# A change to a kernel

A Trainium2 kernel in raw Bass. Each change is traced through the code before it is run; then its result is given, and at the end why.

## The inputs

The reference program's inputs, by name, type and shape:

~~~text
dense_ctx: float32 [1024, 16]
ids: int32 [1024, 32]
tbl_0: float32 [12500, 16]
tbl_1: float32 [125000, 16]
tbl_2: float32 [12500, 16]
tbl_3: float32 [12500, 16]
tbl_4: float32 [1000, 16]
tbl_5: float32 [1250, 16]
tbl_6: float32 [1250, 16]
tbl_7: float32 [1250, 16]
tbl_8: float32 [125000, 16]
tbl_9: float32 [1250, 16]
tbl_10: float32 [1250, 16]
tbl_11: float32 [1250, 16]
tbl_12: float32 [1000, 16]
tbl_13: float32 [1000, 16]
tbl_14: float32 [12500, 16]
tbl_15: float32 [1000, 16]
tbl_16: float32 [1000, 16]
tbl_17: float32 [125000, 16]
tbl_18: float32 [1000, 16]
tbl_19: float32 [1000, 16]
tbl_20: float32 [12500, 16]
tbl_21: float32 [12500, 16]
tbl_22: float32 [1250, 16]
tbl_23: float32 [1250, 16]
tbl_24: float32 [1000, 16]
tbl_25: float32 [12500, 16]
tbl_26: float32 [125000, 16]
tbl_27: float32 [12500, 16]
tbl_28: float32 [12500, 16]
tbl_29: float32 [1000, 16]
tbl_30: float32 [1000, 16]
tbl_31: float32 [125000, 16]
W_top1: float32 [208, 512]
b_top1: float32 [512]
W_top2: float32 [512, 256]
b_top2: float32 [256]
W_top3: float32 [256, 1]
L0_rec_W0: float32 [32, 32, 64]
L0_rec_W1: float32 [32, 64, 64]
L0_rec_W2: float32 [32, 64, 64]
~~~

## The kernel

This version passes the check below.

~~~python
from contextlib import ExitStack
import concourse.bass as bass
from concourse import mybir
F32 = mybir.dt.float32
I32 = mybir.dt.int32
ALU = mybir.AluOpType
ACT = mybir.ActivationFunctionType
AX_X = mybir.AxisListType.X
P = 128
BATCH = 1024
FIELDS = 32
DIM = 16
HK = 64
LAYERS = 3
THREADS = 2
ROWS = 32
COLS = ROWS * DIM
UNITS = BATCH // (THREADS * ROWS)
TILES = BATCH // P
STEPS = FIELDS // 2
B_GATHER = P // FIELDS
GATHERS = ROWS // B_GATHER
Q = P // FIELDS
Q_APART = STEPS // 2
KEPT = 2 * FIELDS + Q_APART
BLOCK = 4
BLOCKS = STEPS // BLOCK
FIRST_STEP = {1: 0, 2: 2 * BLOCK}
DOUBLES = STEPS // 2
AHEAD = 2
SUM_TILES = 4
L0_STEPS = SUM_TILES + 1
DVE_RING = 10
WARM_UP = 16
UNIT_SLOTS = 2 * STEPS + L0_STEPS
DELTA = 16
L2_SLOT = STEPS + L0_STEPS
LEAD = 5
H1, H2 = 512, 256
REST = HK + DIM
MLP_CHUNKS = ((0, 512), (512, 384), (896, 128))
MLP_PARTS = [(layer, j) for layer, width in ((1, H1), (2, H2)) for j in range(width // P)] + [(3, 0)]
MLP_LOADS = 16 * 6
def begin(c, j):
    return DELTA * c + UNIT_SLOTS * j
def sum_slot(c, j):
    if j < 0:
        return begin(c, 0) - 6
    return begin(c, j) + (4 if j > 0 else (20, 10)[c])
def l0_slot(c, j):
    if j < 0:
        return begin(c, 0) - L0_STEPS
    return begin(c, j) + (26 if (c, j) == (0, 0) else STEPS)
def evac0_slot(c, j):
    if j < 0:
        return begin(c, 0) - 0.2
    return begin(c, j) + (32 if (c, j) == (0, 0) else 29)
def pool_doubles(c, j, layer):
    if j == 0 and layer == 1:
        return ()
    if j + AHEAD >= UNITS:
        return {1: (3, 6), 2: (3, 7)}[layer]
    return {1: (6,), 2: ((3, 7), (5,))[c]}[layer]
def by_pool(c, j, layer, i):
    return i // 2 in pool_doubles(c, j, layer)
def dve_positions(c, j, layer):
    return [i for i in range(STEPS) if not by_pool(c, j, layer, i)]
def dve_before(c, j, layer, i=0):
    whole = sum(len(dve_positions(c, n, l)) for n in range(j) for l in (1, 2))
    if layer == 2:
        whole += len(dve_positions(c, j, 1))
    return whole + sum(n < i for n in dve_positions(c, j, layer))
def pool_before(c, j, layer, i=0):
    whole = sum(len(pool_doubles(c, n, l)) for n in range(j) for l in (1, 2))
    if layer == 2:
        whole += len(pool_doubles(c, j, 1))
    return whole + sum(2 * d < i for d in pool_doubles(c, j, layer))
def dve_groups(c, j, layer):
    return [(i, 2) for i in range(0, STEPS, 2) if not by_pool(c, j, layer, i)]
def in_order(works):
    return [work[1:] for work in sorted(works, key=lambda work: work[0])]
def units():
    return [(c, j) for j in range(UNITS) for c in range(THREADS)]
def pe_order():
    works = []
    for c, j in [(c, -1) for c in range(THREADS)] + units():
        at = begin(c, j)
        if j >= 0:
            works += [(at + i, "step", c, j, 1, i) for i in range(STEPS)]
            works += [(at + L2_SLOT + i, "step", c, j, 2, i) for i in range(STEPS)]
        if j + 1 < UNITS:
            works.append((sum_slot(c, j) + 0.5, "sums", c, j + 1, 0, 0))
            works += [(l0_slot(c, j) + i, "layer0", c, j + 1, 0, i) for i in range(L0_STEPS)]
    for n, first in enumerate((begin(0, UNITS - 1) + STEPS, begin(1, UNITS - 1) + STEPS, begin(1, UNITS) + 1)):
        works += [(first + 1.5 * i + 0.7, "mlp", n, i, 0, 0) for i in range(len(MLP_PARTS))]
    return in_order(works)
def z_slot(layer, tile):
    j = 2 * tile + 1
    return {0: evac0_slot(1, j - 1) + 4, 1: begin(1, j) + STEPS + 5, 2: begin(1, j + 1) + 2}[layer]
def act_order():
    works = []
    for c, j in [(c, -1) for c in range(THREADS)] + units():
        at = begin(c, j)
        if j >= 0:
            works.append((at + STEPS, "finish", 1, c, j))
            works.append((at + UNIT_SLOTS, "finish", 2, c, j))
        if j + 1 < UNITS:
            works.append((sum_slot(c, j) + 1.5, "squares", 0, c, j + 1))
            works.append((evac0_slot(c, j), "finish", 0, c, j + 1))
    works += [(z_slot(layer, tile) + 1, "place", layer, tile, 0) for layer in range(LAYERS) for tile in range(TILES)]
    for n, first in enumerate((begin(0, UNITS - 1) + STEPS, begin(1, UNITS - 1) + STEPS, begin(1, UNITS) + 3.5)):
        works += [(first + 1.5 * i + 1.7, "mlp", n, i, 0) for i in range(len(MLP_PARTS))]
    return in_order(works)
def dve_order():
    works = []
    for c, j in units():
        at = begin(c, j)
        works += [(at + i - LEAD, "product", c, j, 1, i, width) for i, width in dve_groups(c, j, 1)]
        works += [(max(at + L2_SLOT + i - LEAD, at + STEPS + 2.5 + i / 100), "product", c, j, 2, i, width)
                  for i, width in dve_groups(c, j, 2)]
    works += [(z_slot(layer, tile), "sum", layer, tile, 0, 0, 0) for layer in range(LAYERS) for tile in range(TILES)]
    return in_order(works)
def pool_order():
    works = []
    for c, j in units():
        at = begin(c, j)
        works += [(at + 2 * d - 5, "product", c, j, 1, d) for d in pool_doubles(c, j, 1)]
        works += [(at + max(L2_SLOT + 2 * d - 5, 20), "product", c, j, 2, d) for d in pool_doubles(c, j, 2)]
        if j + AHEAD < UNITS:
            works += [(at - 3 + 3.7 * e, "gather", c, j + AHEAD, 0, e) for e in range(GATHERS)]
    return in_order(works)
def sp_order():
    works = []
    for c, j in units():
        at = begin(c, j)
        if j + 1 < UNITS:
            works.append((at + 22, "block", c, j + 1, 2))
            works.append((at + 26, "block", c, j + 1, 3))
        if j + 2 < UNITS:
            works.append((at + 28, "stage", c, j + 2, 0))
            works.append((at + 30, "block", c, j + 2, 0))
            works.append((at + 34, "block", c, j + 2, 1))
    works.append((begin(1, UNITS - 2) + UNIT_SLOTS, "mlp", 0, 0, 0))
    return in_order(works)
def cin_tower(nc, dense_ctx, ids, base, table, w_top1, b_top1, w_top2, b_top2, w_top3,
              w0_ab, w0_ba, w0_diag, in_pair, of_field, w1, w2, ident, out):
    with ExitStack() as ctx:
        def sb(name, shape, dt=F32):
            return ctx.enter_context(nc.sbuf_tensor(name, shape, dt))
        def psum(name, shape):
            return ctx.enter_context(nc.psum_tensor(name, shape, F32))
        def sem(name):
            return ctx.enter_context(nc.semaphore(name))
        def sems(name):
            return [sem(f"{name}{c}") for c in range(THREADS)]
        x0_rows = nc.dram_tensor("x0_rows", (THREADS * UNITS * KEPT, COLS), F32, kind="Internal").ap()
        x0_wide = sb("x0_wide", [P, THREADS, 6, BLOCK * COLS])
        dve_ring = sb("dve_ring", [P, THREADS, DVE_RING, COLS])
        pool_ring = sb("pool_ring", [P, THREADS, 2, COLS])
        gathered = sb("gathered", [P, THREADS, 2, GATHERS * DIM])
        pair_squares = sb("pair_squares", [P, THREADS, SUM_TILES, COLS])
        own_squares = sb("own_squares", [P, THREADS, COLS])
        x_sb = sb("x_sb", [P, 2, THREADS, COLS])
        layer_out = sb("layer_out", [P, LAYERS, 2, COLS])
        z_half = sb("z_half", [P, LAYERS, 2, ROWS])
        features = sb("features", [P, 2, BATCH])
        w0_sb = sb("w0_sb", [P, SUM_TILES, HK])
        w0d_sb = sb("w0d_sb", [P, HK])
        in_pair_sb = sb("in_pair_sb", [P, P])
        w_sb = [sb(f"w_sb{l}", [P, STEPS, HK]) for l in (1, 2)]
        ident_sb = sb("ident_sb", [P, P])
        idx = sb("idx", [P, THREADS * UNITS, GATHERS], I32)
        base_sb = sb("base_sb", [P, GATHERS], I32)
        acc = [psum(f"acc{i}", [P, COLS]) for i in range(2)]
        sums_ps = psum("sums_ps", [P, 2, COLS])
        x_ps = psum("x_ps", [P, 4, COLS])
        BANK = {(2, 0): 0, (1, 1): 1, (2, 1): 2, (1, 0): 3}
        w0b_sb = pool_ring[:, 0, 0, 0:SUM_TILES * HK].rearrange("p (t k) -> p t k", k=HK)
        of_field_sb = pool_ring[:, 0, 1, :].rearrange("p (t n) -> p t n", n=P)
        dense = pool_ring[:, 1, 0, 0:TILES * DIM].rearrange("p (t f) -> p t f", f=DIM)
        free0 = x0_wide[:, 0, 0:2, :].rearrange("p a n -> p (a n)")
        taken = [0]
        def mlp(n, rows=P):
            taken[0] += n
            return free0[0:rows, taken[0] - n:taken[0]]
        wt1 = mlp(2 * H1).rearrange("p (c j) -> p c j", c=2)
        wt2 = mlp(H1 // P * H2).rearrange("p (c j) -> p c j", j=H2)
        wt3 = mlp(H2 // P)
        b1 = mlp(H1 // P)
        b2 = mlp(H2 // P)
        y_sb = mlp(BATCH, 1)
        h1 = x0_wide[:, 1, 0:2, :].rearrange("p a (c n) -> p (a c) n", n=BATCH)
        h2 = pair_squares[:, 0].rearrange("p (c s) n -> p c (s n)", c=H2 // P)
        mlp_banks = [sums_ps[:, 0, :], sums_ps[:, 1, :], x_ps[:, BANK[1, 0], :]]
        weights = sem("weights")
        weights_b = sem("weights_b")
        w0_added = sem("w0_added")
        w0_halved = sem("w0_halved")
        w0_summed = sem("w0_summed")
        idx_loaded = sem("idx_loaded")
        idx_made = sem("idx_made")
        rows_gathered = [sems(f"rows_gathered{h}_") for h in range(2)]
        x0_staged = sems("x0_staged")
        near_loaded = sems("near_loaded")
        x0_loaded = [sems(f"x0_loaded{i}_") for i in range(6)]
        sums_made = sem("sums_made")
        squares_made = sem("squares_made")
        dve_made = sems("dve_made")
        dve_used = sems("dve_used")
        pool_made = sems("pool_made")
        pool_used = sems("pool_used")
        layer0_done = sems("layer0_done")
        x_ps_made = {l: sems(f"x_ps_made{l}_") for l in (1, 2)}
        x_sb_made = {l: sems(f"x_sb_made{l}_") for l in (1, 2)}
        out_made = [sems(f"out_made{l}_") for l in range(LAYERS)]
        z_half_made = [sem(f"z_half_made{l}") for l in range(LAYERS)]
        z_made = [sem(f"z_made{l}") for l in range(LAYERS)]
        dense_loaded = sem("dense_loaded")
        mlp_loaded = sem("mlp_loaded")
        dense_turned = sem("dense_turned")
        dense_made = sem("dense_made")
        mlp_done = sem("mlp_done")
        hidden_made = sem("hidden_made")
        y_written = sem("y_written")
        def block_slot(j, block):
            return 2 * (j % 2) + block if block < 2 else 2 + block
        def block_loads(j, block):
            return 16 * (j + 1 if block >= 2 else j // 2 + 1)
        def wait_block(eng, c, j, block):
            eng.wait_ge(x0_loaded[block_slot(j, block)][c], block_loads(j, block))
        def wait_first_step(eng, c, j):
            eng.wait_ge(near_loaded[c], 16 * (j + 1))
        def wait_layer(eng, layer, c, j):
            if layer == 0:
                eng.wait_ge(layer0_done[c], j + 1)
            elif by_pool(c, j, layer, STEPS - 1):
                eng.wait_ge(pool_used[c], pool_before(c, j, layer, STEPS))
            else:
                eng.wait_ge(dve_used[c], dve_before(c, j, layer, STEPS))
        def step_at(layer, i):
            return (FIRST_STEP[layer] + i) % STEPS
        def x0_step(c, j, layer, i, width=1):
            t = step_at(layer, i)
            return x0_wide[:, c, block_slot(j, t // BLOCK), (t % BLOCK) * COLS:(t % BLOCK + width) * COLS]
        def sum_number(c, j):
            return THREADS * j + c
        def sum_banks(c, j):
            if (c, j) == (1, 0):
                return BANK[1, 1]
            return BANK[2, 0] if c == 0 and j != 1 else BANK[2, 1]
        def out_half(c):
            return slice(c * HK, (c + 1) * HK)
        def mlp_number(n, i):
            return len(MLP_PARTS) * n + i
        block = ctx.enter_context(nc.Block())
        @block.sync
        def _(sp):
            def rows_of(c, j):
                return x0_rows[(THREADS * j + c) * KEPT:(THREADS * j + c + 1) * KEPT, :]
            def stage(c, j):
                sp.wait_ge(rows_gathered[j % 2][c], 16 * GATHERS * (j // 2 + 1))
                rows, wide = rows_of(c, j), GATHERS * DIM
                sp.dma_start(bass.AP(rows.tensor, rows.offset, [[wide, P], [FIELDS * COLS, 2], [1, wide]]),
                             gathered[:, c, j % 2, :].unsqueeze(1).broadcast_to([P, 2, wide])).then_inc(x0_staged[c], 16)
                again = Q_APART * B_GATHER
                sp.dma_start(bass.AP(rows.tensor, rows.offset + 2 * FIELDS * COLS, [[wide, again], [1, wide]]),
                             gathered[0:again, c, j % 2, :]).then_inc(x0_staged[c], 16)
            def load_steps(c, j, t, n, done):
                rows = rows_of(c, j)
                src = bass.AP(rows.tensor, rows.offset + t * COLS,
                              [[COLS, FIELDS], [Q_APART * COLS, Q], [1, n * COLS]])
                sp.dma_start(x0_step(c, j, 1, t, n), src).then_inc(done, 16)
            def load_block(c, j, blk):
                if blk == 0:
                    load_steps(c, j, 0, 1, near_loaded[c])
                    load_steps(c, j, 1, BLOCK - 1, x0_loaded[block_slot(j, 0)][c])
                else:
                    load_steps(c, j, blk * BLOCK, BLOCK, x0_loaded[block_slot(j, blk)][c])
            def block_read(c, j, blk):
                last = (BLOCK * blk - FIRST_STEP[2]) % STEPS + BLOCK
                sp.wait_ge(dve_made[c], dve_before(c, j, 2, last))
                if pool_before(c, j, 2, last):
                    sp.wait_ge(pool_made[c], pool_before(c, j, 2, last))
            sp.dma_start(idx[:], ids).then_inc(idx_loaded, 16)
            sp.dma_start(base_sb[:], base).then_inc(idx_loaded, 16)
            sp.dma_start(dense, dense_ctx.rearrange("(t p) f -> p t f", p=P)).then_inc(dense_loaded, 16)
            sp.dma_start(ident_sb[:], ident).then_inc(weights, 16)
            sp.dma_start(w0_sb[:], w0_ab).then_inc(weights_b, 16)
            sp.dma_start(w0b_sb, w0_ba).then_inc(weights_b, 16)
            sp.dma_start(of_field_sb, of_field).then_inc(weights, 16)
            sp.dma_start(w0d_sb[:], w0_diag).then_inc(weights, 16)
            sp.dma_start(in_pair_sb[:], in_pair).then_inc(weights, 16)
            sp.dma_start(w_sb[0][:], w1).then_inc(weights, 16)
            sp.dma_start(w_sb[1][:], w2).then_inc(weights, 16)
            for j in range(2):
                for c in range(THREADS):
                    stage(c, j)
                    sp.wait_ge(x0_staged[c], 32 * (j + 1))
                    for blk in range(BLOCKS if j == 0 else 2):
                        load_block(c, j, blk)
            for work, c, j, blk in in_order_of_sp:
                if work == "stage":
                    stage(c, j)
                elif work == "block":
                    if blk < 2:
                        block_read(c, j - 2, blk)
                        if blk == 0:
                            sp.wait_ge(x0_staged[c], 32 * (j + 1))
                    else:
                        block_read(c, j - 1, blk)
                    load_block(c, j, blk)
                else:
                    for thread in range(THREADS):
                        block_read(thread, UNITS - 2, 1)
                    sp.dma_start(wt1[:, 0, :], w_top1[0:P, :]).then_inc(mlp_loaded, 16)
                    sp.dma_start(wt1[0:REST, 1, :], w_top1[P:, :]).then_inc(mlp_loaded, 16)
                    sp.dma_start(wt2, w_top2.rearrange("(c p) j -> p c j", p=P)).then_inc(mlp_loaded, 16)
                    sp.dma_start(wt3, w_top3).then_inc(mlp_loaded, 16)
                    sp.dma_start(b1, b_top1).then_inc(mlp_loaded, 16)
                    sp.dma_start(b2, b_top2).then_inc(mlp_loaded, 16)
            for n, (first, rows) in enumerate(MLP_CHUNKS):
                sp.wait_ge(hidden_made, mlp_number(n + 1, 0))
                sp.dma_start(out[first:first + rows, :].rearrange("n a -> a n"),
                             y_sb[:, first:first + rows]).then_inc(y_written, 16)
            sp.wait_ge(y_written, 16 * len(MLP_CHUNKS))
        @block.gpsimd
        def _(pool):
            def gather(c, j, e):
                if e == 0 and j >= 2:
                    pool.wait_ge(x0_staged[c], 32 * (j - 1))
                unit = THREADS * j + c
                pool.indirect_dma_start(
                    gathered[:, c, j % 2, e * DIM:(e + 1) * DIM], None, table,
                    bass.IndirectOffsetOnAxis(ap=idx[:, unit, e:e + 1], axis=0)).then_inc(rows_gathered[j % 2][c], 16)
            def product(c, j, layer, d):
                if d == pool_doubles(c, j, layer)[0]:
                    pool.wait_ge(x_sb_made[layer][c], 2 * (j + 1))
                if layer == 1:
                    wait_block(pool, c, j, 2 * d // BLOCK)
                n = pool_before(c, j, layer, 2 * d)
                if n:
                    pool.wait_ge(pool_used[c], n)
                nc.gpsimd.tensor_tensor(
                    pool_ring[:, c], x0_step(c, j, layer, 2 * d, 2).rearrange("p (s n) -> p s n", n=COLS),
                    x_sb[:, layer - 1, c, :].unsqueeze(1).broadcast_to([P, 2, COLS]),
                    ALU.mult).then_inc(pool_made[c], 1)
            pool.wait_ge(idx_loaded, 32)
            nc.gpsimd.tensor_tensor(idx[:, 0, :], idx[:, 0, :], base_sb[:], ALU.add).then_inc(idx_made, 1)
            pool.wait_ge(idx_made, 1)
            for e in range(GATHERS):
                gather(0, 0, e)
            rest = base_sb[:].unsqueeze(1).broadcast_to([P, THREADS * UNITS - 1, GATHERS])
            nc.gpsimd.tensor_tensor(idx[:, 1:, :], idx[:, 1:, :], rest, ALU.add).then_inc(idx_made, 1)
            pool.wait_ge(idx_made, 2)
            for c, j in ((1, 0), (0, 1), (1, 1)):
                for e in range(GATHERS):
                    gather(c, j, e)
            pool.wait_ge(w0_summed, 1)
            for work, c, j, layer, i in in_order_of_pool:
                if work == "gather":
                    gather(c, j, i)
                else:
                    product(c, j, layer, i)
        @block.scalar
        def _(act):
            def squares(c, j):
                n = sum_number(c, j)
                act.wait_ge(sums_made, 4 * (n + 1))
                bank = sum_banks(c, j)
                nc.scalar.activation(pair_squares[:, c, 0:2, :], x_ps[:, bank:bank + 2, :],
                                     ACT.Square).then_inc(squares_made, 1)
                nc.scalar.activation(pair_squares[:, c, 2:4, :], sums_ps[:], ACT.Square).then_inc(squares_made, 1)
                wait_first_step(act, c, j)
                nc.scalar.activation(own_squares[:, c, :], x0_step(c, j, 1, 0), ACT.Square,
                                     scale=Q ** -0.5).then_inc(squares_made, 1)
            def finish(layer, c, j):
                a, h, tile = acc[j % 2], j % 2, j // 2
                wait_layer(act, layer, c, j)
                if layer == 0 and c == 0 and j > 0:
                    act.wait_ge(squares_made, 3 * sum_number(1, j) + 1)
                if layer == 0 and c == 1 and 0 < j < UNITS - 1:
                    act.wait_ge(squares_made, 3 * sum_number(0, j + 1) + 1)
                if layer == 1 and j < UNITS - 1 and (c, j) != (0, 0):
                    act.wait_ge(squares_made, 3 * sum_number(c, j + 1) + 1)
                if layer < 2:
                    for half in range(2):
                        nc.scalar.activation(x_ps[out_half(half), BANK[layer + 1, c], :], a[out_half(c), :],
                                             ACT.Relu).then_inc(x_ps_made[layer + 1][c], 1)
                if tile > 0:
                    act.wait_ge(z_half_made[layer], tile)
                nc.scalar.activation(layer_out[out_half(c), layer, h, :], a[out_half(c), :],
                                     ACT.Relu).then_inc(out_made[layer][c], 1)
                if layer < 2:
                    act.wait_ge(out_made[layer][c], j + 1)
                    for half in range(2):
                        nc.scalar.copy(x_sb[out_half(half), layer, c, :],
                                       layer_out[out_half(c), layer, h, :]).then_inc(x_sb_made[layer + 1][c], 1)
            def place(layer, tile):
                act.wait_ge(z_half_made[layer], tile + 1)
                rows = slice(HK, P) if layer == 1 else slice(0, HK)
                to = features[rows, layer // 2, tile * P:(tile + 1) * P].rearrange("k (h c r) -> k h c r", h=2, c=2)
                for c in range(THREADS):
                    nc.scalar.copy(to[:, :, c, :], z_half[out_half(c), layer, :, :]).then_inc(z_made[layer], 1)
            def hidden(n, i):
                (layer, j), (first, rows) = MLP_PARTS[i], MLP_CHUNKS[n]
                act.wait_ge(mlp_done, mlp_number(n, i) + 1)
                bank = mlp_banks[mlp_number(n, i) % len(mlp_banks)]
                if layer == 3:
                    nc.scalar.copy(y_sb[:, first:first + rows], bank[0:1, 0:rows]).then_inc(hidden_made, 1)
                else:
                    bias, dst = ((b1, h1), (b2, h2))[layer - 1]
                    nc.scalar.activation(dst[:, j, first:first + rows], bank[:, 0:rows], ACT.Relu,
                                         bias=bias[:, j:j + 1]).then_inc(hidden_made, 1)
            act.wait_ge(w0_added, 1)
            nc.scalar.mul(w0_sb[:], w0_sb[:], 0.5).then_inc(w0_halved, 1)
            act.wait_ge(dense_turned, 1)
            for h in range(2):
                nc.scalar.copy(features[HK:REST, 1, h * COLS:(h + 1) * COLS], sums_ps[0:DIM, h, :]).then_inc(dense_made, 1)
            for work, *at in in_order_of_act:
                if work == "squares":
                    squares(*at[1:])
                elif work == "finish":
                    finish(*at)
                elif work == "place":
                    place(*at[:2])
                else:
                    hidden(*at[:2])
        @block.vector
        def _(dve):
            def product(c, j, layer, i, width):
                if i == dve_groups(c, j, layer)[0][0]:
                    dve.wait_ge(x_ps_made[layer][c], 2 * (j + 1))
                if layer == 1 and (i % BLOCK == 0 or by_pool(c, j, layer, i - 1)):
                    wait_block(dve, c, j, i // BLOCK)
                    if i == 0:
                        wait_first_step(dve, c, j)
                n = dve_before(c, j, layer, i)
                if n + width > DVE_RING:
                    dve.wait_ge(dve_used[c], n + width - DVE_RING)
                slot = n % DVE_RING
                nc.vector.tensor_tensor(
                    dve_ring[:, c, slot:slot + width, :],
                    x0_step(c, j, layer, i, width).rearrange("p (s n) -> p s n", n=COLS),
                    x_ps[:, BANK[layer, c], :].unsqueeze(1).broadcast_to([P, width, COLS]),
                    ALU.mult).then_inc(dve_made[c], width)
            def sum_over_d(layer, tile):
                for c in range(THREADS):
                    dve.wait_ge(out_made[layer][c], 2 * tile + 2)
                if tile > 0:
                    dve.wait_ge(z_made[layer], 2 * tile)
                nc.vector.tensor_reduce(z_half[:, layer].rearrange("p h r -> p (h r)"),
                                        layer_out[:, layer].rearrange("p h (r d) -> p (h r) d", d=DIM),
                                        AX_X, ALU.add).then_inc(z_half_made[layer], 1)
            dve.wait_ge(weights_b, 32)
            nc.vector.tensor_tensor(w0_sb[:], w0_sb[:], w0b_sb, ALU.add).then_inc(w0_added, 1)
            dve.wait_ge(dense_made, 2)
            dve.wait_ge(w0_summed, 1)
            nc.vector.tensor_tensor(w0d_sb[:], w0d_sb[:], sums_ps[:, 0, 0:HK], ALU.subtract).then_inc(w0_added, 1)
            for work, c, j, layer, i, width in in_order_of_dve:
                if work == "product":
                    product(c, j, layer, i, width)
                else:
                    sum_over_d(c, j)
        @block.tensor
        def _(pe):
            def sums(c, j):
                n = sum_number(c, j)
                wait_first_step(pe, c, j)
                if n:
                    pe.wait_ge(squares_made, 3 * n)
                if c == 0 and j > 1:
                    pe.wait_ge(dve_made[0], dve_before(0, j - 1, 1))
                    pe.wait_ge(dve_made[1], dve_before(1, j - 2, 2))
                if c == 1 and j > 0 or (c, j) == (0, 1):
                    pe.wait_ge(dve_made[0], dve_before(0, j - 1, 2))
                    if j > 1:
                        pe.wait_ge(dve_made[1], dve_before(1, j - 1, 1))
                bank = sum_banks(c, j)
                for q in range(SUM_TILES):
                    to = x_ps[:, bank + q, :] if q < 2 else sums_ps[:, q - 2, :]
                    rows = slice(q * FIELDS, (q + 1) * FIELDS)
                    nc.tensor.matmul(to, in_pair_sb[rows, :], x0_step(c, j, 1, 0)[rows, :],
                                     start=True, stop=True).then_inc(sums_made, 1)
            def layer0(c, j, i):
                a = acc[j % 2][out_half(c), :]
                if i == 0:
                    if j > 1:
                        pe.wait_ge(out_made[2][c], j - 1)
                    pe.wait_ge(squares_made, 3 * sum_number(c, j) + 1)
                if i >= 2:
                    pe.wait_ge(squares_made, 3 * sum_number(c, j) + (2 if i < SUM_TILES else 3))
                if i < SUM_TILES:
                    nc.tensor.matmul(a, w0_sb[:, i, :], pair_squares[:, c, i, :], start=(i == 0), stop=False)
                else:
                    nc.tensor.matmul(a, w0d_sb[:], own_squares[:, c, :],
                                     start=False, stop=True).then_inc(layer0_done[c], 1)
            def step(c, j, layer, i):
                a = acc[j % 2][out_half(c), :]
                if i == 0:
                    pe.wait_ge(out_made[layer - 1][c], j + 1)
                w = w_sb[layer - 1][:, step_at(layer, i), :]
                first, last = i == 0, i == STEPS - 1
                if by_pool(c, j, layer, i):
                    if i % 2 == 0:
                        pe.wait_ge(pool_made[c], pool_before(c, j, layer, i) + 1)
                    done = nc.tensor.matmul(a, w, pool_ring[:, c, i % 2, :], start=first, stop=last)
                    if i % 2:
                        done.then_inc(pool_used[c], 1)
                else:
                    at, width = [group for group in dve_groups(c, j, layer) if group[0] <= i][-1]
                    n = dve_before(c, j, layer, at)
                    if i == at:
                        pe.wait_ge(dve_made[c], n + width)
                    done = nc.tensor.matmul(a, w, dve_ring[:, c, n % DVE_RING + i - at, :], start=first, stop=last)
                    if i == at + width - 1:
                        done.then_inc(dve_used[c], width)
            def mlp_product(n, i):
                (layer, j), (first, rows) = MLP_PARTS[i], MLP_CHUNKS[n]
                number, cols = mlp_number(n, i), slice(first, first + rows)
                bank, out_cols = mlp_banks[number % len(mlp_banks)][:, 0:rows], slice(j * P, (j + 1) * P)
                if number == 0:
                    pe.wait_ge(mlp_loaded, MLP_LOADS)
                    pe.wait_ge(squares_made, 3 * THREADS * UNITS)
                    pe.wait_ge(dve_made[0], dve_before(0, UNITS - 1, 2))
                if i == 0:
                    for l in range(LAYERS):
                        pe.wait_ge(z_made[l], 2 * (first + rows) // P)
                if number >= len(mlp_banks):
                    pe.wait_ge(hidden_made, number - len(mlp_banks) + 1)
                if layer == 1:
                    nc.tensor.matmul(bank, wt1[:, 0, out_cols], features[:, 0, cols], start=True, stop=False)
                    last = nc.tensor.matmul(bank, wt1[0:REST, 1, out_cols], features[0:REST, 1, cols],
                                            start=False, stop=True)
                elif layer == 2:
                    for k in range(H1 // P):
                        if j == 0:
                            pe.wait_ge(hidden_made, mlp_number(n, MLP_PARTS.index((1, k))) + 1)
                        last = nc.tensor.matmul(bank, wt2[:, k, out_cols], h1[:, k, cols],
                                                start=(k == 0), stop=(k == H1 // P - 1))
                else:
                    for k in range(H2 // P):
                        pe.wait_ge(hidden_made, mlp_number(n, MLP_PARTS.index((2, k))) + 1)
                        last = nc.tensor.matmul(bank[0:1, :], wt3[:, k:k + 1], h2[:, k, cols],
                                                start=(k == 0), stop=(k == H2 // P - 1))
                last.then_inc(mlp_done, 1)
            pe.wait_ge(dense_loaded, 16)
            pe.wait_ge(weights, 16 * 6)
            for t in range(TILES):
                last = nc.tensor.matmul(sums_ps[0:DIM, t // 4, t % 4 * P:(t % 4 + 1) * P],
                                        dense[:, t, :], ident_sb[:], start=True, stop=True)
            last.then_inc(dense_turned, 1)
            pe.wait_ge(w0_halved, 1)
            pe.wait_ge(dense_made, 2)
            for t in range(SUM_TILES):
                last = nc.tensor.matmul(sums_ps[:, 0, 0:HK], of_field_sb[:, t, :], w0_sb[:, t, :],
                                        start=(t == 0), stop=(t == SUM_TILES - 1))
            last.then_inc(w0_summed, 1)
            pe.wait_ge(rows_gathered[0][0], 16 * GATHERS)
            for _ in range(WARM_UP):
                nc.tensor.matmul(acc[1][:, 0:P], ident_sb[:], ident_sb[:], start=True, stop=True)
            pe.wait_ge(w0_added, 2)
            for work, *at in in_order_of_pe:
                if work == "sums":
                    sums(*at[:2])
                elif work == "layer0":
                    layer0(at[0], at[1], at[3])
                elif work == "step":
                    step(*at)
                else:
                    mlp_product(*at[:2])
in_order_of_pe, in_order_of_act, in_order_of_dve = pe_order(), act_order(), dve_order()
in_order_of_pool, in_order_of_sp = pool_order(), sp_order()
def kernel(**inputs):
    import numpy as np
    import concourse.bacc as bacc
    from concourse.bass_utils import run_bass_kernel_spmd
    w0 = np.asarray(inputs["L0_rec_W0"])
    p, step = np.meshgrid(np.arange(P), np.arange(STEPS), indexing="ij")
    field_at = (p // Q + step + Q_APART * (p % Q)) % FIELDS
    field = field_at[:, 0]
    a, b = np.triu_indices(FIELDS, 1)
    slot = np.arange(len(a))
    arrays = {"w0_diag": w0[field, field], "ident": np.eye(P, dtype=np.float32)}
    for name, values in (("w0_ab", w0[a, b]), ("w0_ba", w0[b, a])):
        tiles = np.zeros((P, SUM_TILES, HK), np.float32)
        tiles[slot % P, slot // P] = values
        arrays[name] = tiles
    arrays["of_field"] = np.zeros((P, SUM_TILES, P), np.float32)
    arrays["of_field"][slot % P, slot // P] = (a[:, None] == field) | (b[:, None] == field)
    arrays["in_pair"] = np.concatenate([arrays["of_field"][:, q, q * FIELDS:(q + 1) * FIELDS].T for q in range(Q)])
    for name in ("b_top1", "b_top2", "W_top3"):
        arrays[name] = np.asarray(inputs[name]).reshape(-1, P).T
    for name in ["dense_ctx", "W_top1", "W_top2"]:
        arrays[name] = np.asarray(inputs[name])
    tables = [np.asarray(inputs[f"tbl_{f}"]) for f in range(FIELDS)]
    arrays["table"] = np.concatenate(tables)
    starts = np.concatenate([[0], np.cumsum([len(rows) for rows in tables])[:-1]]).astype(np.int32)
    arrays["base"] = np.repeat(np.repeat(starts, B_GATHER)[:, None], GATHERS, axis=1)
    ids = np.asarray(inputs["ids"]).reshape(THREADS * UNITS, B_GATHER, GATHERS, FIELDS)
    arrays["ids"] = ids.transpose(3, 1, 0, 2).reshape(P, THREADS * UNITS, GATHERS)
    for layer in (1, 2):
        arrays[f"w{layer}"] = np.asarray(inputs[f"L0_rec_W{layer}"])[field_at, p % HK]
    nc = bacc.Bacc("TRN2", target_bir_lowering=False, num_devices=1)
    ap, feed = {}, {}
    for name, value in arrays.items():
        feed[f"in_{name}"] = np.ascontiguousarray(value)
        ap[name] = nc.dram_tensor(f"in_{name}", value.shape, mybir.dt.from_np(value.dtype), kind="ExternalInput").ap()
    out = nc.dram_tensor("out_y", (BATCH, 1), F32, kind="ExternalOutput").ap()
    cin_tower(nc, ap["dense_ctx"], ap["ids"], ap["base"], ap["table"], ap["W_top1"], ap["b_top1"],
              ap["W_top2"], ap["b_top2"], ap["W_top3"], ap["w0_ab"], ap["w0_ba"], ap["w0_diag"], ap["in_pair"], ap["of_field"],
              ap["w1"], ap["w2"], ap["ident"], out)
    result = run_bass_kernel_spmd(nc, [feed], core_ids=[0])
    return result.results[0]["out_y"]
~~~

## The check

Each version is built for the chip and then run in the instruction-level simulator with its race detector on. The run must end, and the outputs must be finite and agree with the reference within bounds. A version can fail by a data race, a semaphore race, a deadlock, NaN or inf, wrong values, a read of memory that it has not written, or a refusal by the build. The simulator fills memory that was never written with NaN and refuses most reads of bytes that still belong to an earlier tile.

## Change 1, to the kernel above

~~~diff
--- before.py
+++ after.py
@@ -39,7 +39,8 @@
 H1, H2 = 512, 256
 REST = HK + DIM
 MLP_CHUNKS = ((0, 512), (512, 384), (896, 128))
-MLP_PARTS = [(layer, j) for layer, width in ((1, H1), (2, H2)) for j in range(width // P)] + [(3, 0)]
+MLP_PARTS = [(layer, j) for layer, width in ((1, H1), (2, H2)) for j in range(width // HK)] + [(3, 0)]
+MLP_STEPS = {1: 2, 2: H1 // P, 3: H2 // P}
 MLP_LOADS = 16 * 6
 def begin(c, j):
     return DELTA * c + UNIT_SLOTS * j
@@ -77,6 +78,25 @@
     return whole + sum(2 * d < i for d in pool_doubles(c, j, layer))
 def dve_groups(c, j, layer):
     return [(i, 2) for i in range(0, STEPS, 2) if not by_pool(c, j, layer, i)]
+def mlp_plan():
+    first = [begin(c, UNITS - 1) + STEPS for c in range(THREADS)]
+    last = [begin(c, UNITS) for c in range(THREADS)]
+    layer1, layer2 = range(H1 // HK), range(H1 // HK, (H1 + H2) // HK)
+    end = len(MLP_PARTS) - 1
+    runs = [(0, first[0], [(0, i) for i in layer1[0:2]]),
+            (1, first[1], [(0, i) for i in layer1[2:4]]),
+            (0, last[0], [(0, i) for i in layer1[4:8]] + [(0, i) for i in layer2[0:2]]),
+            (0, last[1], [(0, layer2[2])] + [(1, i) for i in layer1[0::2]] + [(0, end)] + [(2, i) for i in layer1[0::2]]
+             + [(1, i) for i in layer2[0::2]] + [(2, i) for i in layer2[0::2]] + [(1, end), (2, end)]),
+            (1, last[1], [(0, layer2[3])] + [(1, i) for i in layer1[1::2]] + [(2, i) for i in layer1[1::2]]
+             + [(1, i) for i in layer2[1::2]] + [(2, i) for i in layer2[1::2]])]
+    plan = []
+    for half, at, parts in runs:
+        for n, i in parts:
+            steps = MLP_STEPS[MLP_PARTS[i][0]]
+            plan.append((at, at + steps * MLP_CHUNKS[n][1] / COLS, half, n, i))
+            at = plan[-1][1]
+    return sorted(plan)
 def in_order(works):
     return [work[1:] for work in sorted(works, key=lambda work: work[0])]
 def units():
@@ -91,8 +111,9 @@
         if j + 1 < UNITS:
             works.append((sum_slot(c, j) + 0.5, "sums", c, j + 1, 0, 0))
             works += [(l0_slot(c, j) + i, "layer0", c, j + 1, 0, i) for i in range(L0_STEPS)]
-    for n, first in enumerate((begin(0, UNITS - 1) + STEPS, begin(1, UNITS - 1) + STEPS, begin(1, UNITS) + 1)):
-        works += [(first + 1.5 * i + 0.7, "mlp", n, i, 0, 0) for i in range(len(MLP_PARTS))]
+    for number, (at, end, half, n, i) in enumerate(mlp_plan()):
+        steps = MLP_STEPS[MLP_PARTS[i][0]]
+        works += [(at + (end - at) * k / steps, "mlp", number, half, n, i, k) for k in range(steps)]
     return in_order(works)
 def z_slot(layer, tile):
     j = 2 * tile + 1
@@ -108,8 +129,7 @@
             works.append((sum_slot(c, j) + 1.5, "squares", 0, c, j + 1))
             works.append((evac0_slot(c, j), "finish", 0, c, j + 1))
     works += [(z_slot(layer, tile) + 1, "place", layer, tile, 0) for layer in range(LAYERS) for tile in range(TILES)]
-    for n, first in enumerate((begin(0, UNITS - 1) + STEPS, begin(1, UNITS - 1) + STEPS, begin(1, UNITS) + 3.5)):
-        works += [(first + 1.5 * i + 1.7, "mlp", n, i, 0) for i in range(len(MLP_PARTS))]
+    works += [(end, "mlp", number, half, n, i) for number, (at, end, half, n, i) in enumerate(mlp_plan())]
     return in_order(works)
 def dve_order():
     works = []
@@ -140,7 +160,7 @@
             works.append((at + 28, "stage", c, j + 2, 0))
             works.append((at + 30, "block", c, j + 2, 0))
             works.append((at + 34, "block", c, j + 2, 1))
-    works.append((begin(1, UNITS - 2) + UNIT_SLOTS, "mlp", 0, 0, 0))
+    works.append((begin(0, UNITS - 1) + 1, "mlp", 0, 0, 0))
     return in_order(works)
 def cin_tower(nc, dense_ctx, ids, base, table, w_top1, b_top1, w_top2, b_top2, w_top3,
               w0_ab, w0_ba, w0_diag, in_pair, of_field, w1, w2, ident, out):
@@ -186,12 +206,13 @@
         wt1 = mlp(2 * H1).rearrange("p (c j) -> p c j", c=2)
         wt2 = mlp(H1 // P * H2).rearrange("p (c j) -> p c j", j=H2)
         wt3 = mlp(H2 // P)
-        b1 = mlp(H1 // P)
-        b2 = mlp(H2 // P)
+        b1 = mlp(H1 // HK)
+        b2 = mlp(H2 // HK)
         y_sb = mlp(BATCH, 1)
         h1 = x0_wide[:, 1, 0:2, :].rearrange("p a (c n) -> p (a c) n", n=BATCH)
         h2 = pair_squares[:, 0].rearrange("p (c s) n -> p c (s n)", c=H2 // P)
-        mlp_banks = [sums_ps[:, 0, :], sums_ps[:, 1, :], x_ps[:, BANK[1, 0], :]]
+        mlp_banks = [sums_ps[:, 0, :], sums_ps[:, 1, :], x_ps[:, BANK[1, 0], :], x_ps[:, BANK[2, 0], :]]
+        number_of = {(n, i): number for number, (_, _, _, n, i) in enumerate(mlp_plan())}
         weights = sem("weights")
         weights_b = sem("weights_b")
         w0_added = sem("w0_added")
@@ -250,8 +271,6 @@
             return BANK[2, 0] if c == 0 and j != 1 else BANK[2, 1]
         def out_half(c):
             return slice(c * HK, (c + 1) * HK)
-        def mlp_number(n, i):
-            return len(MLP_PARTS) * n + i
         block = ctx.enter_context(nc.Block())
         @block.sync
         def _(sp):
@@ -310,8 +329,7 @@
                         block_read(c, j - 1, blk)
                     load_block(c, j, blk)
                 else:
-                    for thread in range(THREADS):
-                        block_read(thread, UNITS - 2, 1)
+                    block_read(0, UNITS - 2, 1)
                     sp.dma_start(wt1[:, 0, :], w_top1[0:P, :]).then_inc(mlp_loaded, 16)
                     sp.dma_start(wt1[0:REST, 1, :], w_top1[P:, :]).then_inc(mlp_loaded, 16)
                     sp.dma_start(wt2, w_top2.rearrange("(c p) j -> p c j", p=P)).then_inc(mlp_loaded, 16)
@@ -319,7 +337,7 @@
                     sp.dma_start(b1, b_top1).then_inc(mlp_loaded, 16)
                     sp.dma_start(b2, b_top2).then_inc(mlp_loaded, 16)
             for n, (first, rows) in enumerate(MLP_CHUNKS):
-                sp.wait_ge(hidden_made, mlp_number(n + 1, 0))
+                sp.wait_ge(hidden_made, number_of[n, len(MLP_PARTS) - 1] + 1)
                 sp.dma_start(out[first:first + rows, :].rearrange("n a -> a n"),
                              y_sb[:, first:first + rows]).then_inc(y_written, 16)
             sp.wait_ge(y_written, 16 * len(MLP_CHUNKS))
@@ -401,16 +419,16 @@
                 to = features[rows, layer // 2, tile * P:(tile + 1) * P].rearrange("k (h c r) -> k h c r", h=2, c=2)
                 for c in range(THREADS):
                     nc.scalar.copy(to[:, :, c, :], z_half[out_half(c), layer, :, :]).then_inc(z_made[layer], 1)
-            def hidden(n, i):
+            def hidden(number, half, n, i):
                 (layer, j), (first, rows) = MLP_PARTS[i], MLP_CHUNKS[n]
-                act.wait_ge(mlp_done, mlp_number(n, i) + 1)
-                bank = mlp_banks[mlp_number(n, i) % len(mlp_banks)]
+                act.wait_ge(mlp_done, number + 1)
+                bank = mlp_banks[number % len(mlp_banks)]
                 if layer == 3:
                     nc.scalar.copy(y_sb[:, first:first + rows], bank[0:1, 0:rows]).then_inc(hidden_made, 1)
                 else:
                     bias, dst = ((b1, h1), (b2, h2))[layer - 1]
-                    nc.scalar.activation(dst[:, j, first:first + rows], bank[:, 0:rows], ACT.Relu,
-                                         bias=bias[:, j:j + 1]).then_inc(hidden_made, 1)
+                    nc.scalar.activation(dst[out_half(j % 2), j // 2, first:first + rows], bank[out_half(half), 0:rows],
+                                         ACT.Relu, bias=bias[out_half(half), j:j + 1]).then_inc(hidden_made, 1)
             act.wait_ge(w0_added, 1)
             nc.scalar.mul(w0_sb[:], w0_sb[:], 0.5).then_inc(w0_halved, 1)
             act.wait_ge(dense_turned, 1)
@@ -424,7 +442,7 @@
                 elif work == "place":
                     place(*at[:2])
                 else:
-                    hidden(*at[:2])
+                    hidden(*at)
         @block.vector
         def _(dve):
             def product(c, j, layer, i, width):
@@ -514,35 +532,37 @@
                     done = nc.tensor.matmul(a, w, dve_ring[:, c, n % DVE_RING + i - at, :], start=first, stop=last)
                     if i == at + width - 1:
                         done.then_inc(dve_used[c], width)
-            def mlp_product(n, i):
+            def mlp_step(number, half, n, i, k):
                 (layer, j), (first, rows) = MLP_PARTS[i], MLP_CHUNKS[n]
-                number, cols = mlp_number(n, i), slice(first, first + rows)
-                bank, out_cols = mlp_banks[number % len(mlp_banks)][:, 0:rows], slice(j * P, (j + 1) * P)
-                if number == 0:
+                cols, w_cols = slice(first, first + rows), slice(j * HK, (j + 1) * HK)
+                bank = mlp_banks[number % len(mlp_banks)][out_half(half), 0:rows]
+                if number == 0 and k == 0:
                     pe.wait_ge(mlp_loaded, MLP_LOADS)
                     pe.wait_ge(squares_made, 3 * THREADS * UNITS)
+                    pe.wait_ge(dve_made[1], dve_before(1, UNITS - 2, 2, STEPS))
+                    pe.wait_ge(pool_made[1], pool_before(1, UNITS - 2, 2, STEPS))
                     pe.wait_ge(dve_made[0], dve_before(0, UNITS - 1, 2))
-                if i == 0:
-                    for l in range(LAYERS):
-                        pe.wait_ge(z_made[l], 2 * (first + rows) // P)
-                if number >= len(mlp_banks):
+                if number == len(mlp_banks) - 1 and k == 0:
+                    pe.wait_ge(dve_made[0], dve_before(0, UNITS - 1, 2, STEPS))
+                if number >= len(mlp_banks) and k == 0:
                     pe.wait_ge(hidden_made, number - len(mlp_banks) + 1)
                 if layer == 1:
-                    nc.tensor.matmul(bank, wt1[:, 0, out_cols], features[:, 0, cols], start=True, stop=False)
-                    last = nc.tensor.matmul(bank, wt1[0:REST, 1, out_cols], features[0:REST, 1, cols],
-                                            start=False, stop=True)
+                    if k == 0:
+                        for l in range(LAYERS):
+                            pe.wait_ge(z_made[l], 2 * (first + rows) // P)
+                    rows_in = slice(0, REST if k else P)
+                    w, x = wt1[rows_in, k, w_cols], features[rows_in, k, cols]
                 elif layer == 2:
-                    for k in range(H1 // P):
-                        if j == 0:
-                            pe.wait_ge(hidden_made, mlp_number(n, MLP_PARTS.index((1, k))) + 1)
-                        last = nc.tensor.matmul(bank, wt2[:, k, out_cols], h1[:, k, cols],
-                                                start=(k == 0), stop=(k == H1 // P - 1))
-                else:
-                    for k in range(H2 // P):
-                        pe.wait_ge(hidden_made, mlp_number(n, MLP_PARTS.index((2, k))) + 1)
-                        last = nc.tensor.matmul(bank[0:1, :], wt3[:, k:k + 1], h2[:, k, cols],
-                                                start=(k == 0), stop=(k == H2 // P - 1))
-                last.then_inc(mlp_done, 1)
+                    for before in (2 * k, 2 * k + 1):
+                        pe.wait_ge(hidden_made, number_of[n, MLP_PARTS.index((1, before))] + 1)
+                    w, x = wt2[:, k, w_cols], h1[:, k, cols]
+                else:
+                    for before in (2 * k, 2 * k + 1):
+                        pe.wait_ge(hidden_made, number_of[n, MLP_PARTS.index((2, before))] + 1)
+                    w, x, bank = wt3[:, k:k + 1], h2[:, k, cols], bank[0:1, :]
+                done = nc.tensor.matmul(bank, w, x, start=(k == 0), stop=(k == MLP_STEPS[layer] - 1))
+                if k == MLP_STEPS[layer] - 1:
+                    done.then_inc(mlp_done, 1)
             pe.wait_ge(dense_loaded, 16)
             pe.wait_ge(weights, 16 * 6)
             for t in range(TILES):
@@ -567,7 +587,7 @@
                 elif work == "step":
                     step(*at)
                 else:
-                    mlp_product(*at[:2])
+                    mlp_step(*at)
 in_order_of_pe, in_order_of_act, in_order_of_dve = pe_order(), act_order(), dve_order()
 in_order_of_pool, in_order_of_sp = pool_order(), sp_order()
 def kernel(**inputs):
@@ -588,8 +608,9 @@
     arrays["of_field"] = np.zeros((P, SUM_TILES, P), np.float32)
     arrays["of_field"][slot % P, slot // P] = (a[:, None] == field) | (b[:, None] == field)
     arrays["in_pair"] = np.concatenate([arrays["of_field"][:, q, q * FIELDS:(q + 1) * FIELDS].T for q in range(Q)])
-    for name in ("b_top1", "b_top2", "W_top3"):
-        arrays[name] = np.asarray(inputs[name]).reshape(-1, P).T
+    for name in ("b_top1", "b_top2"):
+        arrays[name] = np.tile(np.asarray(inputs[name]).reshape(-1, HK).T, (2, 1))
+    arrays["W_top3"] = np.asarray(inputs["W_top3"]).reshape(-1, P).T
     for name in ["dense_ctx", "W_top1", "W_top2"]:
         arrays[name] = np.asarray(inputs[name])
     tables = [np.asarray(inputs[f"tbl_{f}"]) for f in range(FIELDS)]
~~~

### Trace

1. The diff in order.
 - `MLP_PARTS` is cut by `HK`: 8 parts of layer 1, 4 of layer 2 and 1 of layer 3. `MLP_STEPS` is new.
 - `mlp_plan()` gives start, end, half, chunk and part, sorted by start.
 - `pe_order` issues each matmul of a part at its own time. `act_order` issues `hidden` by end time.
 - `sp_order` moves the MLP loads to 556.
 - `b1` and `b2` widen to 8 and 4 columns. `mlp_banks` gains `x_ps` bank 0. `number_of` replaces `mlp_number`.
 - SP waits one thread's `block_read`, and its output waits use `number_of`.
 - `hidden` reads a half bank and writes a half of `h1` or `h2`.
 - `mlp_step` replaces `mlp_product`, with new waits on `dve_made` and `pool_made`.
 - The host tiles the biases twice.

2. Plan numbers. `UNIT_SLOTS` = 37 and `UNITS` = 16, so `first` = [571, 587] and `last` = [592, 608]. Layer-1 parts are 0..7, layer-2 parts 8..11, and `end` = 12. The 39 entries sort as follows.
 - 0: 571-573. 1: 573-575. 2: 587-589 (half 1). 3: 589-591 (half 1). 4..7: 592-600. 8: 600-604. 9: 604-608.
 - 10 and 11: 608-612. 12..19: pairs over 612-618.
 - 20: 618-618.5, half 1, (2,1). 21: 618-620, half 0, (0,12).
 - 22: 618.5-619. 23: 619-619.5. 24: 619.5-620. All three are half 1.
 - 25: 620-620.5, half 0, (2,0). 26: 620-623, half 1, (1,9). 27..29: up to 622, half 0. 30: 622-625. 31: 623-626. 32: 625-628. 33: 626-627. The last is 38.

3. Weight loads. Does anything still read thread 0's slots 0 and 1 at 556? `free0` belongs to even units; the last is unit 14. `block_read(0, 14, 1)` has `last` = (4-8)%16+4 = 16, hence all DVE and Pool products of that unit. Unit 15 sits in slots 2..5. The region uses 1024+1024+2+8+4+1024 = 3086 of 4096 columns, so it fits.

4. `h1` overlays thread 1's slots 0 and 1. The dropped SP wait for thread 1 reappears on PE: `dve_made[1]` and `pool_made[1]` through layer 2 of (1,14), before number 0. ACT writes `h1` only after `mlp_done`, which follows. The square of step 0 is covered by `squares_made` at 96. This is closed.

5. Early banks. Numbers 0 and 1 use `sums_ps`, freed by all 96 squares. Number 2 uses bank 3, whose DVE readers are covered by `dve_before(0, 15, 2)`. Number 3 uses bank 0 and waits for all `dve_made[0]`. Could that wait deadlock, since thread 0's steps run to 591? The final DVE group is i = 12, as Pool has doubles 3 and 7. PE issued step 12 at 588, before 589, so that product needs nothing later on PE. There is no cycle.

6. Operands. Half outputs start at partition 0 or 64, and the Trainium skill's PSUM page makes bits and collisions a matter of bank × 32-partition quadrant, so 26 (bank 2, half 1) and 30 (bank 2, half 0) do not disturb each other. `dst[..., j // 2]` reaches 3 for `h1` and 1 for `h2`. The biases are duplicated on both halves and indexed by j. `wt1[rows_in, k, w_cols]` matches the loaded rows, 128 and then 80.

7. Completion order around 21. PE work times are: 20 k0 618, 21 k0 618, 20 k1 618.25, 22 k0 618.5, 22 k1 618.75, 21 k1 619, 23 k0 619, 23 k1 619.25, 24 at 619.5 and 619.75. The order in which parts finish is 20, 22, 21, 23, 24. ACT sorts by end: 20 (618.5), 22 (619), 23 (619.5), 21 (620), 24 (620), with 21 ahead of 24 by stable sort. Does `act.wait_ge(mlp_done, number + 1)` stay sound? `hidden(22)` waits for 23, which includes 22 and 21. `hidden(23)` waits for 24, which includes 23. `hidden(21)` follows with 21 already complete. Reads of finished sums hold here, and no wait is circular.

8. `hidden_made` values: `hidden(20)` makes 21, `hidden(22)` makes 22, `hidden(23)` makes 23, `hidden(21)` makes 24. Does bank reuse follow this order? Number 25 takes bank 25 % 4 = 1 and half 0; number 21 took 21 % 4 = 1 and half 0. PE waits `hidden_made >= 25 - 4 + 1` = 22, which `hidden(22)` meets. The copy `nc.scalar.copy(y_sb[...], bank[0:1, 0:rows])` for 21 is two ACT instructions later. Other waits of 25 k0 are `z_made`, at 16, and these are earlier. PE next waits for 23 at number 26, after 25 k0. So nothing orders PE's write of bank 1, partitions 0-63, columns 0-127 after ACT's read of partition 0, columns 0-511 there.

9. The output DMA of chunk 0: `sp.wait_ge(hidden_made, number_of[0, 12] + 1)` is also 22. The write of `y_sb[:, 0:512]` is increment 24. SP may therefore read `y_sb` before ACT writes it; nothing else SP waits on covers that. The bytes there are old `x0_wide` data from unit 14, hence written and finite. This second pair has no ordering either.

10. Remaining count checks. After `hidden(24)` = 25 the order is 25, 27, 28, 29, 26 (=30), 30, 31, 33, 32 (=34). Number 30 waits for 27 and its half-0 predecessor in bank 2 was 18. Numbers 33 to 36 need chunk 2's layer-1 parts, at most number 29, and wait up to 30, which includes them. Number 37 k1 asks for 33, which misses `hidden(32)`, but 37 k0 already waited for 34. The last outputs wait for 38 and 39. `hidden(29)` waits for 30 completions, supplied by 26's last matmul at 622.25, and 30 k0 before it needs only 27. These close.

11. Semaphores: `mlp_done` is incremented by PE alone and `hidden_made` by ACT alone, each in queue order, so the counts are determinate; they simply name the wrong event.

12. Forecast: the loads, shapes and early banks close. The threshold 22 leaves the ACT instruction that makes increment 24 unordered against PE's reuse of bank 1 and against SP's read of `y_sb`. Both are missing orders on every schedule, since the required event lies after the awaited one. Wrong values could follow, but the race detector should meet the unordered accesses first.

Verdict before the run: it fails with a data race (chance of passing: 4 in 100).

### Result

The version failed with a data race.

~~~text
PsumBankConflict: PSUM bank conflict (core 0): PE WRITE(sums_ps) and the earlier Activation READ(sums_ps) both use PSUM bank 3, partitions 0-31, and nothing orders them: the earlier instruction is Activation instruction #523 and engine PE is only synchronized with Activation instructions through #521.
Prior Instruction I-2601 : ACT TensorCopy wait:S[mlp_done]>=22 out=[dt.float32@x0_wide_set+2062:[[24576, 1], [1, 512]]] in=[dt.float32@sums_ps_set+512:[[1024, 1], [1, 512]]]  update:S[hidden_made]++1
Current Instruction I-6188 :  PE Matmult wait:S[z_made2]>=16 out=[dt.float32@sums_ps_set+512:[[1024, 64], [1, 128]]] in=[dt.float32@features_set+896:[[2048, 128], [1, 128]], dt.float32@x0_wide_set:[[24576, 128], [1, 64]]] start_tensor_calc=True stop_tensor_calc=False tile_size=(128, 64) tile_position=(0, 0) 
~~~

## Trying a fix

Steps 8 and 9 found this: Activation #523 is the copy of number 21, whose increment is 24, while PE and SP wait for 22. The same slip hits number 36: `hidden(32)` is increment 34, but its bank wait is 33. Waits need ACT's order.

~~~diff
--- before.py
+++ after.py
@@ -213,5 +213,6 @@
         h2 = pair_squares[:, 0].rearrange("p (c s) n -> p c (s n)", c=H2 // P)
         mlp_banks = [sums_ps[:, 0, :], sums_ps[:, 1, :], x_ps[:, BANK[1, 0], :], x_ps[:, BANK[2, 0], :]]
-        number_of = {(n, i): number for number, (_, _, _, n, i) in enumerate(mlp_plan())}
+        mlp_reads = [work[1:] for work in in_order_of_act if work[0] == "mlp"]
+        number_of = {part[2:]: made for made, part in enumerate(mlp_reads)}
         weights = sem("weights")
         weights_b = sem("weights_b")
@@ -546,5 +547,7 @@
                     pe.wait_ge(dve_made[0], dve_before(0, UNITS - 1, 2, STEPS))
                 if number >= len(mlp_banks) and k == 0:
-                    pe.wait_ge(hidden_made, number - len(mlp_banks) + 1)
+                    readers = [made for made, (m, h, _, _) in enumerate(mlp_reads)
+                               if m < number and h == half and (number - m) % len(mlp_banks) == 0]
+                    pe.wait_ge(hidden_made, max([number - len(mlp_banks)] + readers) + 1)
                 if layer == 1:
                     if k == 0:
~~~

Every `hidden_made` wait now names ACT's position, and a bank is reused only after all earlier reads of its same half. Number 25 waits for 24, number 36 for 34, and SP's first output for 24. The raised waits could deadlock, but the 24th increment needs 24 completions, supplied at 619.25, and the 34th needs work at 627.25; both precede their waits. Number 30 still waits for 27. An unseen fault in the tail remains possible. Chance of passing: 90 in 100.

The patched version passed the check.

The pass confirms that the failing accesses are ordered and that no new deadlock appeared; the patched version was not run on a chip. The patch cures the fault and gives up no part of the change. The new `number_of`, which moves SP's wait, and the raised wait of number 36 were not tested alone. "Every `hidden_made` wait now names ACT's position" is false: the bank wait keeps `number - len(mlp_banks)`, and number 30 still waits for 27 by it. `hidden` keeps `number + 1` on `mlp_done`, sound only through ACT's order.

## Why change 1 failed

The deciding rule comes from the code: a threshold on `hidden_made` covers a part only if it is at least that part's place in ACT's order. The plan is numbered by start time, while ACT works by end time. The passing kernel used one order on both engines, so `mlp_number` was also the count.

A chip is exposed too: the code leaves an overwrite of unread sums possible, and the Trainium skill's PSUM page says a TensorE write and a ScalarE read of one bank and quadrant at once raise an error and spoil the read. The version was not run on a chip, so whether they would overlap in time is not shown.

The trace in hindsight. Step 8 decided it, on the order worked out in step 7. Step 10 is false where it closes the remaining counts: it misses number 36 (half 0), which reuses the bank of number 32 (36 % 4 = 32 % 4 = 0, half 0) after a wait for 33. That wait is met by `hidden(33)`, while `hidden(32)` is increment 34, so the same fault stands there a second time. In the patched version `readers` raises that wait to 34.

Step 9's second fault, SP reading `y_sb` after a wait for 22, is real by the code but was not reported. The patched version does not have it, since `number_of` now holds places in ACT's order and SP waits for 24. The pass also supports steps 3 to 6 on the loads, overlays, operands and early banks, which the repair leaves in place, as far as the simulator goes.

To carry over. When a change interleaves work items of different lengths, list the order in which each engine finishes them, and check every semaphore threshold against the incrementing engine's order instead of the start number.
